# A change to a kernel

A Trainium2 kernel in Tile for eight cores. Each change is traced through the code before it is run; then its result is given, and at the end why.

## The inputs

From the reference program:

~~~python
kernel_name = 'mk_flamingo_gated_d2_seqx_r4_d0dbe0'
~~~

The reference program's inputs, by name, type and shape, before any split over the cores:

~~~text
x: bfloat16 [4, 512, 512]
ctx_512: bfloat16 [4, 512, 128]
g_xattn: bfloat16 [2]
g_ffn: bfloat16 [2]
L0_ffn_w_gate: bfloat16 [512, 8]
L0_ffn_w_gate_up: bfloat16 [8, 512, 512]
L0_ffn_w_down: bfloat16 [8, 256, 512]
L0_ffn_w_sh_gate_up: bfloat16 [512, 2048]
L0_ffn_w_sh_down: bfloat16 [1024, 512]
L1_ffn_gate_w: bfloat16 [512, 32]
L1_ffn_wg: bfloat16 [32, 512, 192]
L1_ffn_wu: bfloat16 [32, 512, 192]
L1_ffn_wd: bfloat16 [32, 192, 512]
L1_ffn_sg: bfloat16 [512, 384]
L1_ffn_su: bfloat16 [512, 384]
L1_ffn_sd: bfloat16 [384, 512]
~~~

## The kernel

This version passes the check below.

~~~python
from concourse import mybir
import concourse.bass as bass
from concourse.masks import make_identity
ACT = mybir.ActivationFunctionType
ALU = mybir.AluOpType
AX = mybir.AxisListType
BF = mybir.dt.bfloat16
F32 = mybir.dt.float32
HF = mybir.dt.float16
T = 128
NP = 2
NS = 11
def input_shard_spec():
    return {
        "x": (("core_a", "core_b"), "hbm", None),
        "ctx_512": (("core_a", "core_b"), None, None),
    }
def kernel(tc, ins, outs):
    nc = tc.nc
    mm = nc.tensor.matmul
    from contextlib import ExitStack
    with ExitStack() as es:
        wp = es.enter_context(tc.sbuf_pool(name="wp", bufs=1))
        cp = es.enter_context(tc.sbuf_pool(name="cp", bufs=1))
        kp = es.enter_context(tc.sbuf_pool(name="kp", bufs=2))
        ps = es.enter_context(tc.psum_pool(name="ps", bufs=1))
        es2 = ExitStack()
        ps2 = es2.enter_context(tc.psum_pool(name="ps2", bufs=1))
        x = ins["x"].rearrange("b s f -> (b s) f")
        ctx = ins["ctx_512"].rearrange("b s f -> (b s) f")
        ctxs = cp.tile([128, 4, 128], BF, name="ctxs")
        nc.sync.dma_start(out=ctxs[:], in_=ctx.rearrange("(k p) f -> p k f", p=128))
        xin = cp.tile([128, NP, 512], BF, name="xin", tag="xin")
        nc.scalar.dma_start(out=xin[:], in_=x.rearrange("(t p) f -> p t f", p=128))
        gat = cp.tile([128, 4], BF, name="gat")
        nc.scalar.dma_start(out=gat[:, 0:2], in_=ins["g_xattn"][:].partition_broadcast(128))
        nc.scalar.dma_start(out=gat[:, 2:4], in_=ins["g_ffn"][:].partition_broadcast(128))
        wr0 = cp.tile([128, 4, 8], BF, name="wr0")
        nc.scalar.dma_start(out=wr0[:], in_=ins["L0_ffn_w_gate"].rearrange("(p k) e -> p k e", k=4))
        wr1 = cp.tile([128, 4, 32], BF, name="wr1")
        nc.scalar.dma_start(out=wr1[:], in_=ins["L1_ffn_gate_w"].rearrange("(p k) e -> p k e", k=4))
        def load_l0():
            slots = []
            for e in range(8):
                w = wp.tile([128, 4608], BF, name=f"L0_{e}", tag=f"P{NS - 8 + e}")
                slots.append(w)
            gu0 = [w[:, 0:2048].rearrange("p (k f) -> p k f", k=4) for w in slots]
            wd0 = [w[:, 2048:3072].rearrange("p (j f) -> p j f", j=2) for w in slots]
            sgu = [[slots[2 * k + h][:, 3072:4096] for h in range(2)] for k in range(4)]
            sd0 = [w[:, 4096:4608] for w in slots]
            shg = ins["L0_ffn_w_sh_gate_up"].rearrange("(p k) f -> p k f", k=4)
            for e in range(8):
                nc.sync.dma_start(out=slots[e][:, 3072:4096], in_=shg[:, e // 2, 1024 * (e % 2):1024 * (e % 2) + 1024])
            for e in range(8):
                nc.sync.dma_start(out=sd0[e], in_=ins["L0_ffn_w_sh_down"][128 * e:128 * e + 128, :])
            for e in range(8):
                nc.sync.dma_start(out=gu0[e], in_=ins["L0_ffn_w_gate_up"][e].rearrange("(p k) f -> p k f", k=4))
                nc.sync.dma_start(out=wd0[e], in_=ins["L0_ffn_w_down"][e].rearrange("(j p) h -> p j h", p=128))
            W.update(gu0=gu0, wd0=wd0, sgu=sgu, sd0=sd0)
        def load_l1():
            sg1 = wp.tile([128, 4, 384], BF, name="sg1")
            su1 = wp.tile([128, 4, 384], BF, name="su1")
            sd1 = wp.tile([128, 3, 512], BF, name="sd1")
            nc.sync.dma_start(out=sg1[:], in_=ins["L1_ffn_sg"].rearrange("(p k) f -> p k f", k=4))
            nc.sync.dma_start(out=su1[:], in_=ins["L1_ffn_su"].rearrange("(p k) f -> p k f", k=4))
            nc.sync.dma_start(out=sd1[:], in_=ins["L1_ffn_sd"].rearrange("(j p) h -> p j h", p=128))
            wg1, wu1, wd1 = [], [], []
            for q in range(16):
                w = wp.tile([128, 4608], BF, name=f"L1_{q}", tag=f"P{q % NS}")
                g = w[:, 0:1536].rearrange("p (k z f) -> p k z f", z=2, k=4)
                u = w[:, 1536:3072].rearrange("p (k z f) -> p k z f", z=2, k=4)
                d = w[:, 3072:4608].rearrange("p (j h) -> p j h", j=3)
                wg1.append(w[:, 0:1536].rearrange("p (k f) -> p k f", k=4))
                wu1.append(w[:, 1536:3072].rearrange("p (k f) -> p k f", k=4))
                wd1.append(d)
                for z in range(2):
                    nc.sync.dma_start(out=g[:, :, z], in_=ins["L1_ffn_wg"][2 * q + z].rearrange("(p k) f -> p k f", k=4))
                    nc.sync.dma_start(out=u[:, :, z], in_=ins["L1_ffn_wu"][2 * q + z].rearrange("(p k) f -> p k f", k=4))
                nc.sync.dma_start(out=d, in_=ins["L1_ffn_wd"][2 * q:2 * q + 2].rearrange("z f h -> (z f) h").rearrange("(j p) h -> p j h", p=128))
            W.update(sg1=sg1, su1=su1, sd1=sd1, wg1=wg1, wu1=wu1, wd1=wd1)
        W = {}
        load_l0()
        load_l1()
        ET = mybir.EngineType
        G = nc.gpsimd
        idb = cp.tile([128, 128], BF, name="idb")
        make_identity(nc, idb[:])
        msk = cp.tile([128, 8], F32, name="msk")
        G.memset(msk[:], 1.0)
        G.affine_select(msk[:], msk[:], pattern=[[-16, 8]], compare_op=ALU.is_ge, fill=0.0, base=0, channel_multiplier=1)
        G.affine_select(msk[:], msk[:], pattern=[[16, 8]], compare_op=ALU.is_ge, fill=0.0, base=15, channel_multiplier=-1)
        idh = cp.tile([128, 128], HF, name="idh")
        G.tensor_copy(idh[:], idb[:])
        mhalf = cp.tile([128, 1], F32, name="mhalf")
        G.memset(mhalf[:], -0.5)
        V = cp.tile([128, 4, 8, 32], BF, name="V")
        G.memset(V[:], 1.0)
        ones = kp.tile([128, 128], BF, name="ones", tag="kT0", bufs=1)
        G.memset(ones[:], 1.0)
        econ = cp.tile([128, 1], F32, name="econ")
        G.memset(econ[:], 2.718281828459045)
        mone = cp.tile([128, 1], F32, name="mone")
        G.memset(mone[:], -1.0)
        xsafe = []
        for t in range(NP):
            xsafe.append(cp.tile([128, 512], F32, name=f"xsafe{t}"))
            G.memset(xsafe[t][:], 0.0)
        tg = cp.tile([128, 4], F32, name="tg")
        idf = cp.tile([128, 128], F32, name="idf")
        wr0f = cp.tile([128, 4, 8], F32, name="wr0f")
        wr1f = cp.tile([128, 4, 32], F32, name="wr1f")
        KT = cp.tile([128, 8, 512], BF, name="KT")
        kT = kp.tile([128, 512], BF, name="kT", tag="a", bufs=3)
        nbi = cp.tile([128, 1], mybir.dt.int32, name="nbi")
        def prepare_keys():
            kn = ps2.tile([128, 4, 128], BF, name="kn", tag="g", bufs=3)
            for k in range(4):
                nc.tensor.transpose(kn[:, k, :], ctxs[:, k, :], idb[:])
            nc.vector.tensor_copy(kT[:], kn[:].rearrange("p k f -> p (k f)"))
        def key_mask(vs):
            for v in vs:
                nc.vector.tensor_scalar(KT[:, v, :], kT[:], msk[:, v:v + 1], None, op0=ALU.mult)
        def check_keys():
            sq = kp.tile([128, 512], F32, name="sq", tag="xf", bufs=1)
            cf = ctxs[:].rearrange("p k f -> p (k f)")
            nc.vector.tensor_tensor(sq[:], cf, cf, op=ALU.mult)
            nk = kp.tile([128, 32], F32, name="nk")
            nc.vector.reduce_sum(nk[:], sq[:].rearrange("p (v d) -> p v d", d=16), axis=AX.X)
            nm1 = kp.tile([128, 1], F32, name="nm1")
            nc.vector.reduce_max(nm1[:], nk[:], axis=AX.X)
            big = kp.tile([128, 1], BF, name="big")
            nc.vector.tensor_scalar(big[:], nm1[:], 200.0, None, op0=ALU.is_gt)
            yield 0, 0
            yield 0, 3.0
            nbig = ps2.tile([128, 1], F32, name="nbig", tag="S", bufs=3)
            mm(nbig[:], ones[:], big[:], start=True, stop=True)
            nc.vector.tensor_copy(nbi[:], nbig[:])
            unsafe.append(nc.values_load(nbi[0:1, 0:1], engines=(ET.Pool,), min_val=0, max_val=128))
            with tc.If(unsafe[0] != 0):
                safe_attention(0, 0, xn0)
        flags = {}
        cbs0 = {}
        owner = [None]
        spawned = []
        def until(f):
            while f not in flags:
                yield 0, 0.3
        joint = []
        pvd = ps.tile([128, 512], F32, name="pvd", tag="pv", bufs=1)
        x32 = []
        stt = {}
        def reset():
            flags.clear()
            x32[:] = [xin[:, t, :] for t in range(NP)]
        reset()
        def stats(t, lo=0, hi=4, x=None):
            x = x32[t] if x is None else x
            if lo == 0:
                stt[t] = kp.tile([128, 4, 6], F32, name="st", tag=f"st{t}")
            for c in range(lo, hi):
                nc.vector.bn_stats(stt[t][:, c, :], x[:, 128 * c:128 * c + 128])
        def layernorm(t, dt=HF):
            mv = kp.tile([128, 2], F32, name="mv")
            nc.vector.bn_aggr(mv[:], stt[t][:])
            ve = kp.tile([128, 1], F32, name="ve")
            nc.vector.tensor_scalar_add(ve[:], mv[:, 1:2], 1e-5)
            rs = kp.tile([128, 1], F32, name="rs")
            nc.gpsimd.tensor_tensor(rs[:], ve[:], mhalf[:], op=ALU.pow)
            yield 0, 1.3, 1
            xn = kp.tile([128, 512], HF, name="xn") if dt == HF else cp.tile([128, 512], F32, name="xnf")
            xo, xi = xn[:], x32[t][:]
            if dt == HF:
                xo = xn[:].rearrange("p (g v d) -> p v g d", g=4, v=8)
                xi = xi.rearrange("p (v g d) -> p v g d", g=4, v=8)
            nc.vector.tensor_scalar(xo, xi, mv[:, 0:1], rs[:], op0=ALU.subtract, op1=ALU.mult)
            yield 0, 0.8, 1
            return xn
        def transposed32(xn, dst):
            pt = ps2.tile([128, 4, 128], F32, name="ptf", tag="S", bufs=3)
            for c in range(4):
                nc.tensor.transpose(pt[:, c, :], xn[:, c::4], idf[:])
            xf = kp.tile([128, 4, 128], F32, name="xf", tag="xf", bufs=1)
            nc.vector.tensor_copy(dst, pt[:])
            nc.vector.tensor_copy(xf[:], pt[:])
            return xf
        def transposed(xn, strided):
            pt = ps2.tile([128, 4, 128], HF, name="pt", tag="S", bufs=3)
            for c in range(4):
                src = xn[:, c::4] if strided else xn[:, 128 * c:128 * c + 128]
                nc.tensor.transpose(pt[:, c, :], src, idh[:])
            xT = kp.tile([128, 4, 128], HF, name="xT")
            nc.vector.tensor_copy(xT[:], pt[:])
            return xT
        def safe_attention(L, t, xn):
            P = nc.gpsimd
            prod = cp.tile([128, 64, 16], F32, name="prod", tag="every1")
            sc = kp.tile([128, 512], F32, name="sc", bufs=1)
            kb = kp.tile([128, 64, 16], BF, name="kb", bufs=1)
            ob = kp.tile([128, 16], F32, name="sob", bufs=1)
            one = kp.tile([128, 1], F32, name="sone", bufs=1)
            flat = prod[:].rearrange("p k d -> p (k d)")
            def keys(k, v):
                P.dma_start(out=kb[:], in_=ctx[64 * k:64 * k + 64, 16 * v:16 * v + 16].partition_broadcast(128))
            def fold(op):
                P.tensor_copy(flat[:, 0:512], sc[:])
                n = 256
                while n:
                    a, b = flat[:, 0:n], flat[:, n:2 * n]
                    if op == ALU.max:
                        P.tensor_tensor(b, b, a, op=ALU.subtract)
                        P.tensor_scalar(b, b, 0.0, None, op0=ALU.max)
                    P.tensor_tensor(a, a, b, op=ALU.add)
                    n //= 2
            for v in range(8):
                for g in range(4):
                    q = xn[:, 128 * g + 16 * v:128 * g + 16 * v + 16].unsqueeze(1).broadcast_to([128, 64, 16])
                    for k in range(8):
                        keys(k, v)
                        P.tensor_tensor(prod[:], kb[:], q, op=ALU.mult)
                        for n in (8, 4, 2):
                            P.tensor_tensor(prod[:, :, 0:n], prod[:, :, 0:n], prod[:, :, n:2 * n], op=ALU.add)
                        P.tensor_tensor(sc[:, 64 * k:64 * k + 64], prod[:, :, 0], prod[:, :, 1], op=ALU.add)
                    fold(ALU.max)
                    P.tensor_scalar(sc[:], sc[:], flat[:, 0:1], 0.25, op0=ALU.subtract, op1=ALU.mult)
                    P.tensor_tensor(sc[:], econ[:].broadcast_to([128, 512]), sc[:], op=ALU.pow)
                    fold(ALU.add)
                    P.tensor_tensor(one[:], flat[:, 0:1], mone[:], op=ALU.pow)
                    P.tensor_tensor(one[:], one[:], tg[:, L:L + 1], op=ALU.mult)
                    P.memset(ob[:], 0.0)
                    for k in range(8):
                        keys(k, v)
                        P.tensor_tensor(prod[:], kb[:], sc[:, 64 * k:64 * k + 64].unsqueeze(2).broadcast_to([128, 64, 16]), op=ALU.mult)
                        n = 32
                        while n:
                            P.tensor_tensor(prod[:, 0:n, :], prod[:, 0:n, :], prod[:, n:2 * n, :], op=ALU.add)
                            n //= 2
                        P.tensor_tensor(ob[:], ob[:], prod[:, 0, :], op=ALU.add)
                    P.tensor_scalar(ob[:], ob[:], one[:], None, op0=ALU.mult)
                    h = 16 * (4 * v + g)
                    P.tensor_tensor(xsafe[t][:, h:h + 16], ob[:], x32[t][:, h:h + 16], op=ALU.add)
        def attention(L, t, go=None, done=None, pre=None, den=2):
            if pre is not None:
                qT, xn = pre
            else:
                xn = yield from layernorm(t)
                with tc.If(unsafe[0] != 0):
                    safe_attention(L, t, xn)
                qT = transposed(xn, False)
                yield 0.3, 0.5
            while go is not None and go not in flags:
                yield 0, 0.3
            pend = []
            skip = [0]
            xnew = kp.tile([128, 512], F32, name=f"x32_{t}", tag=f"x32_{t}")
            def pv_step(p):
                v, kt, e, pv = p
                for g in range(4):
                    mm(pv[:, 4 * (v % 2) + g, 0:17], e[:, g, :], V[:, kt, v, 0:17],
                       start=(v % 2 == 0 and kt == 0 and g == 0),
                       stop=(v % 2 == 1 and kt == 3 and g == 3), skip_group_check=True)
                if kt == 3 and v % 2 == 1:
                    c = v // 2
                    rec = kp.tile([128, 8], F32, name="rec")
                    ov = kp.tile([128, 8, 17], F32, name="ov")
                    if c < 3:
                        nc.vector.tensor_copy(ov[:], pv[:, :, 0:17])
                    else:
                        ov = pv
                    nc.vector.reciprocal(rec[:], ov[:, :, 16])
                    tmp = kp.tile([128, 8, 16], F32, name="tmp")
                    nc.vector.scalar_tensor_tensor(tmp[:], ov[:, :, 0:16], tg[:, L:L + 1],
                                                   rec[:].unsqueeze(2).broadcast_to([128, 8, 16]), op0=ALU.mult, op1=ALU.mult)
                    xs = slice(128 * c, 128 * c + 128)
                    nc.vector.tensor_tensor(xnew[:, xs], x32[t][:, xs], tmp[:].rearrange("p h d -> p (h d)"), op=ALU.add)
                    nc.vector.copy_predicated(xnew[:, xs], nbi[:].broadcast_to([128, 128]), xsafe[t][:, xs])
                    stats(t, c, c + 1, xnew)
                    skip[0] = 2
            for v in range(8):
                if v == 5:
                    flags["half"] = 1
                pv = pvd[:, 256 * (v // 2 % 2):256 * (v // 2 % 2) + 256].rearrange("p (h d) -> p h d", h=8)
                for kt in range(4):
                    S = ps2.tile([128, 4, T], F32, name="S", tag="S", bufs=3)
                    mm(S[:].rearrange("p g t -> p (g t)"), KT[:, v, kt * 128:kt * 128 + 128],
                       qT[:].rearrange("p g t -> p (g t)"), start=True, stop=True)
                    e = kp.tile([128, 4, T], BF, name="e", tag="e", bufs=5)
                    nc.scalar.activation(e[:], S[:], ACT.Exp, scale=0.25)
                    if owner[0] is None:
                        owner[0] = (L, t)
                    skip[0] -= 1
                    for _ in range(2):
                        if len(pend) >= 2 and owner[0] == (L, t) and skip[0] <= 0:
                            pv_step(pend.pop(0))
                    pend.append((v, kt, e, pv))
                    yield 0.37, 0.3 * (kt % den == den - 1), 1
            if done:
                flags[done] = 1
            yield 0, 0.6, 1
            while owner[0] not in (None, (L, t)):
                yield 0, 0.2, 1
            for p in pend:
                pv_step(p)
            owner[0] = None
            x32[t] = xnew
            yield 0.3, 2.0, 1
        def router0(t, xT):
            lg = ps2.tile([128, 8], F32, name="lg", tag="S", bufs=3)
            for k in range(4):
                mm(lg[:], xT[:, k, :], wr0f[:, k, :], start=(k == 0), stop=(k == 3))
            l = kp.tile([128, 8], F32, name="l")
            nc.scalar.copy(l[:], lg[:])
            yield 0.4, 1.0, 1
            m8 = kp.tile([128, 8], F32, name="m8")
            nc.vector.max(m8[:], l[:])
            nm = kp.tile([128, 1], F32, name="nm")
            nc.vector.tensor_scalar_mul(nm[:], m8[:, 0:1], -1.0)
            ex = kp.tile([128, 8], F32, name="ex")
            nc.scalar.activation(ex[:], l[:], ACT.Exp, bias=nm[:])
            yield 0, 1.5, 1
            em = kp.tile([128, 8], F32, name="em")
            sm = kp.tile([128, 1], F32, name="sm")
            nc.vector.scalar_tensor_tensor(em[:], l[:], m8[:, 1:2], ex[:], op0=ALU.is_ge, op1=ALU.mult, accum_out=sm[:])
            rr = kp.tile([128, 1], F32, name="rr")
            nc.vector.reciprocal(rr[:], sm[:])
            cb = kp.tile([128, 8], HF, name="cb")
            nc.vector.tensor_scalar_mul(cb[:], em[:], rr[:])
            for h in range(2):
                if h == 0:
                    yield 0, 1.5, 1
                pc = ps2.tile([128, 4, T], F32, name="pc", tag="S", bufs=3)
                for e in range(4):
                    mm(pc[:, e, :], cb[:, 4 * h + e:4 * h + e + 1].broadcast_to([128, 128]), idh[:], start=True, stop=True)
                nc.scalar.copy(cbs0[t][:, 4 * h:4 * h + 4, :], pc[:])
                yield 0.27, 0.4, 1
            flags[f"cb{t}"] = 1
        def router1(t, xT):
            lg = ps2.tile([128, 32], F32, name="lg", tag="S", bufs=3)
            for k in range(4):
                mm(lg[:], xT[:, k, :], wr1f[:, k, :], start=(k == 0), stop=(k == 3))
            l = kp.tile([128, 32], F32, name="l1")
            nc.scalar.copy(l[:], lg[:])
            th = kp.tile([128, 32], F32, name="th1")
            nc.scalar.activation(th[:], lg[:], ACT.Tanh, scale=0.5)
            yield 0.4, 1.0, 1
            m8 = kp.tile([128, 8], F32, name="m8")
            nc.vector.max(m8[:], l[:])
            nc.vector.tensor_scalar(th[:], th[:], 0.5, 0.5, op0=ALU.mult, op1=ALU.add)
            em = kp.tile([128, 32], F32, name="em1")
            sm = kp.tile([128, 1], F32, name="sm")
            nc.vector.scalar_tensor_tensor(em[:], l[:], m8[:, 5:6], th[:], op0=ALU.is_ge, op1=ALU.mult, accum_out=sm[:])
            nc.vector.tensor_scalar_add(sm[:], sm[:], 1e-20)
            rr = kp.tile([128, 1], F32, name="rr")
            nc.vector.reciprocal(rr[:], sm[:])
            cb = kp.tile([128, 32], HF, name="cb1")
            nc.vector.tensor_scalar_mul(cb[:], em[:], rr[:])
            for h in range(8):
                if h == 0:
                    yield 0, 1.5, 1
                pc = ps2.tile([128, 4, T], F32, name="pc", tag="S", bufs=3)
                for e in range(4):
                    mm(pc[:, e, :], cb[:, 4 * h + e:4 * h + e + 1].broadcast_to([128, 128]), idh[:], start=True, stop=True)
                nc.scalar.copy(cbs1[:, 4 * h:4 * h + 4, t, :], pc[:])
                flags[f"cr{t}{h}"] = 1
                yield 0.27, 0.2, 1
            flags[f"cr{t}"] = 1
        def silu_mul(gu, cbs, keep=False):
            n, w = gu.shape[1], gu.shape[3]
            th = kp.tile([128, n, w], F32, name="th", tag="th")
            nc.scalar.activation(th[:], gu[:, :, 0, :], ACT.Tanh, scale=0.5)
            nc.vector.scalar_tensor_tensor(th[:], th[:], 1.0, gu[:, :, 0, :], op0=ALU.add, op1=ALU.mult)
            a = kp.tile([128, n, w], HF, name="a", tag="al" if keep else "a", bufs=7 if keep else 3)
            nc.vector.scalar_tensor_tensor(a[:], th[:], 0.5, gu[:, :, 1, :], op0=ALU.mult, op1=ALU.mult)
            if isinstance(cbs, list):
                for m, parts in enumerate(cbs):
                    for lo, hi, c in parts:
                        nc.vector.tensor_tensor(a[lo:hi, m], a[lo:hi, m], c[lo:hi], op=ALU.mult)
            elif cbs is not None:
                nc.vector.tensor_tensor(a[:], a[:], cbs, op=ALU.mult)
            return a
        def pipeline(units):
            gus, acts = {}, {}
            N = len(units)
            for n in range(N + 2):
                first = True
                if n < N:
                    gen = units[n][0]()
                    while True:
                        try:
                            y = next(gen)
                        except StopIteration as ex:
                            gus[n] = ex.value
                            break
                        if first and 1 <= n:
                            acts[n - 1] = silu_mul(gus.pop(n - 1), *units[n - 1][1:2], *units[n - 1][3:])
                            first = False
                        yield y
                elif n == N:
                    acts[n - 1] = silu_mul(gus.pop(n - 1), *units[n - 1][1:2], *units[n - 1][3:])
                if n >= 2:
                    yield from units[n - 2][2](acts.pop(n - 2))
        def ffn0(t, go=None):
            xn = yield from layernorm(t, F32)
            xT = kp.tile([128, 4, 128], HF, name="xT")
            xf = transposed32(xn, xT[:])
            yield 1.1, 0.7, 1
            cbs0[t] = cbs = kp.tile([128, 8, T], HF, name="cbs", bufs=2)
            spawned.append(router0(t, xf))
            acc = []
            def accum(*a, **k):
                if not acc:
                    acc.append(ps.tile([128, 512], F32, name="acc", tag="acc", bufs=1))
                mm(acc[0][:], *a, **k)
            def shared(grp):
                def gu_fn():
                    if go and grp == 1:
                        yield from until(go)
                    gu = ps2.tile([128, 2, 2, T], F32, name="gu", tag="g", bufs=3)
                    for m in range(2):
                        for z in range(2):
                            for k in range(4):
                                lw = W["sgu"][k][z][:, (2 * grp + m) * 128:(2 * grp + m) * 128 + 128]
                                mm(gu[:, m, z, :], lw, xT[:, k, :], start=(k == 0), stop=(k == 3))
                        yield 0.53, 0
                    return gu
                def down(a):
                    for m in range(2):
                        accum(a[:, m, :], W["sd0"][2 * grp + m], start=(grp == 0 and m == 0), stop=False)
                    yield 0.53, 0
                return gu_fn, None, down
            def routed(e):
                def gu_fn():
                    yield from until(f"cb{t}")
                    gu = ps2.tile([128, 2, 2, T], F32, name="gu", tag="g", bufs=3)
                    for m in range(2):
                        for z in range(2):
                            for k in range(4):
                                lw = W["gu0"][e][:, k, 256 * z + m * 128:256 * z + m * 128 + 128]
                                mm(gu[:, m, z, :], lw, xT[:, k, :], start=(k == 0), stop=(k == 3))
                        yield 0.53, 0
                    return gu
                def down(a):
                    for m in range(2):
                        accum(a[:, m, :], W["wd0"][e][:, m, :], start=False, stop=(e == 7 and m == 1))
                    yield 0.53, 0
                return gu_fn, cbs[:, e, :].unsqueeze(1).broadcast_to([128, 2, T]), down
            yield from pipeline([shared(g) for g in range(4)] + [routed(e) for e in range(8)])
            nc.vector.scalar_tensor_tensor(x32[t][:], acc[0][:], tg[:, 2:3], x32[t][:], op0=ALU.mult, op1=ALU.add)
            stats(t)
            yield 0, 2.4, 1
        xT2 = kp.tile([128, 4, 2, T], HF, name="xT2", bufs=1)
        cbs1 = cp.tile([128, 32, 2, T], HF, name="cbs1")
        accs = {}
        accn = {0: 0, 1: 0}
        def f1_group(q, js, ts, late=None):
            wid = len(ts) * T
            xs = [xT2[:, k, ts[0]:ts[-1] + 1] for k in range(4)]
            def gu_fn():
                if q is None and js == [2]:
                    yield from until("f01")
                if q is not None:
                    for t in ts:
                        yield from until(f"cr{t}{q // 2}")
                if joint:
                    gu = joint[0].tile([128, 4, 2, T], F32, name="gu", tag="G", bufs=2)
                else:
                    gu = ps2.tile([128, 2, 2, T], F32, name="gu", tag="g", bufs=3)
                gu = gu[:, 0:len(js), :, 0:wid]
                for n, j in enumerate(js):
                    for z in range(2):
                        for k in range(4):
                            w = ((W["sg1"], W["su1"]) if q is None else (W["wg1"][q], W["wu1"][q]))[z]
                            mm(gu[:, n, z, :], w[:, k, 128 * j:128 * j + 128], xs[k], start=(k == 0), stop=(k == 3))
                    yield 0.53 * len(ts), 0
                return gu
            def down(a):
                if late is not None:
                    late.extend((a[:, n, :], W["wd1"][q][:, j, :]) for n, j in enumerate(js))
                    return
                for n, j in enumerate(js):
                    wd = W["sd1"][:, j, :] if q is None else W["wd1"][q][:, j, :]
                    for m, t in enumerate(ts):
                        accn[t] += 1
                        if t == 0:
                            if t not in accs:
                                accs[t] = ps.tile([128, 512], F32, name="acc0", tag="acc", bufs=1)
                            mm(accs[t][:], a[:, n, m * T:m * T + T], wd, start=(accn[t] == 1), stop=(accn[t] == 51))
                        else:
                            if t not in accs:
                                accs[t] = [ps.tile([128, 256], F32, name="acc1a", tag="pv", bufs=1),
                                           joint[0].tile([128, 256], F32, name="acc1b", tag="acc1b", bufs=1)]
                            for h in range(2):
                                mm(accs[t][h][:], a[:, n, :], wd[:, 256 * h:256 * h + 256], start=(accn[t] == 1), stop=False)
                    if accn[ts[0]] == 51 and ts == [0]:
                        fin(0)
                yield 0.27 * len(ts) * len(js), 0
            cb = None
            if q is not None:
                ca, cc = [cbs1[:, 2 * q + z, ts[0]:ts[-1] + 1].rearrange("p t f -> p (t f)") for z in range(2)]
                cb = [((0, 128, ca),), ((0, 64, ca), (64, 128, cc)), ((0, 128, cc),)]
                cb = [cb[j] for j in js]
            return gu_fn, cb, down, late is not None
        def ffn1_pre(t):
            xn = yield from layernorm(t, F32)
            xf = transposed32(xn, xT2[:, :, t, :])
            yield 1.1, 0.7, 1
            spawned.append(router1(t, xf))
        def fin(t):
            nc.vector.scalar_tensor_tensor(res[t][:], accs[t][:], tg[:, 3:4], x32[t][:], op0=ALU.mult, op1=ALU.add)
        def chain0():
            yield from attention(0, 0, None, "a00", (qT0, xn0))
            yield from ffn0(0)
            flags["f00"] = 1
            yield from attention(1, 0, "a01", "a10", den=3)
            yield from ffn1_pre(0)
            yield from pipeline([f1_group(q, js, [0]) for q in [None] + list(range(QA)) for js in ([0, 1], [2])])
            flags["g0"] = 1
        def chain1():
            yield from until("half")
            yield from attention(0, 1, "a00", "a01")
            yield from ffn0(1, "f00")
            flags["f01"] = 1
            yield from attention(1, 1, "a10")
            yield from ffn1_pre(1)
            yield from until("cr1")
            yield from until("g0")
            late = []
            es2.close()
            joint.append(es.enter_context(tc.psum_pool(name="ps3", bufs=1)))
            yield from pipeline([f1_group(q, [0, 1, 2], [1]) for q in [None] + list(range(NS - 2))]
                                + [f1_group(q, [0, 1, 2], [1], late) for q in range(NS - 2, NS)]
                                + [f1_group(q, [0, 1, 2], [0]) for q in range(NS, 16)]
                                + [f1_group(q, [0, 1, 2], [1], late) for q in range(NS, 16)])
            for h in range(2):
                hs = slice(256 * h, 256 * h + 256)
                for n, (a, wd) in enumerate(late):
                    mm(accs[1][h][:], a, wd[:, hs], start=False, stop=(n == len(late) - 1))
                nc.vector.scalar_tensor_tensor(res[1 + h][:], accs[1][h][:], tg[:, 3:4], x32[1][:, hs], op0=ALU.mult, op1=ALU.add)
            yield 1, 0
        def sched(gens):
            now = 0.0
            st = [[0.0, 0, g] for g in gens]
            while st or spawned:
                while spawned:
                    st.append([now, 1, spawned.pop()])
                ok = [c for c in st if c[0] <= now + 0.1]
                if not ok:
                    now = min(c[0] for c in st)
                    continue
                c = max(ok, key=lambda c: (c[1], -c[0]))
                y = next(c[2], None)
                if y is None:
                    st.remove(c)
                    continue
                now += y[0]
                c[0] = now + y[1]
                c[1] = y[2] if len(y) > 2 else 0
        QA = NS
        res = [cp.tile([128, n], BF, name=f"res{n}_{i}") for i, n in enumerate((512, 256, 256))]
        def drain(g):
            while True:
                try:
                    next(g)
                except StopIteration as ex:
                    return ex.value
        with tc.manual_schedule(engines={ET.PE, ET.Activation, ET.DVE}):
            nc.scalar.activation(tg[:], msk[:, 0:4], ACT.Exp)
            prepare_keys()
            key_mask([0])
            stats(0)
            xn0 = drain(layernorm(0))
            qT0 = transposed(xn0, False)
            nc.vector.tensor_copy(V[:, :, :, 0:16], ctxs[:].rearrange("p k (v d) -> p k v d", v=8))
            key_mask([1, 2])
            unsafe = []
            ck = check_keys()
            next(ck)
            spawned.append(ck)
            key_mask([3, 4, 5, 6, 7])
            nc.scalar.activation(tg[:], gat[:], ACT.Tanh)
            nc.vector.tensor_copy(idf[:], idb[:])
            nc.vector.tensor_copy(wr0f[:], wr0[:])
            nc.vector.tensor_copy(wr1f[:], wr1[:])
            stats(1)
            sched([chain0(), chain1()])
        ev = [cp.tile([128, 8, n], BF, name=f"every{i}", tag=("KT", "every1", "every2")[i]) for i, n in enumerate((512, 256, 256))]
        o = outs[0].rearrange("b s f -> (b s) f").rearrange("(r t p) f -> t p r f", r=8, t=NP)
        where = [(0, slice(0, 512)), (1, slice(0, 256)), (1, slice(256, 512))]
        with tc.collective(replica_groups=[list(range(8))], shared_outs=[e[:] for e in ev], sems=3) as cc:
            for i in range(3):
                cc.remote_dma_broadcast_einops(ev[i][:], res[i][:], remote_sem=cc.sems[i], repeat="R p f -> S p R f")
            for i in range(3):
                cc.wait_inc(cc.sems[i], 16, acquire=[ev[i][:]])
        for i, (t, fs) in enumerate(where):
            for h in range(4 if i == 0 else 2):
                n = 2 if i == 0 else 4
                eng = nc.sync if h % 2 == 0 else nc.scalar
                eng.dma_start(out=o[t, :, n * h:n * h + n, fs], in_=ev[i][:, n * h:n * h + n])
~~~

## The check

Each version is built for the chip and then run in the instruction-level simulator with its race detector on. The run must end, and the outputs must be finite and agree with the reference within bounds. A version can fail by a data race, a semaphore race, a deadlock, NaN or inf, wrong values, a read of memory that it has not written, or a refusal by the build. The simulator fills memory that was never written with NaN and refuses most reads of bytes that still belong to an earlier tile. Tile gives a tile its slot at its first write; tiles of one tag take their slots in the order in which the code first writes them, while other ready work may be reordered; a deadlock over slots is found when the kernel is built.

## Change 1, to the kernel above

~~~diff
--- before.py
+++ after.py
@@ -57,16 +57,18 @@
                 nc.sync.dma_start(out=gu0[e], in_=ins["L0_ffn_w_gate_up"][e].rearrange("(p k) f -> p k f", k=4))
                 nc.sync.dma_start(out=wd0[e], in_=ins["L0_ffn_w_down"][e].rearrange("(j p) h -> p j h", p=128))
             W.update(gu0=gu0, wd0=wd0, sgu=sgu, sd0=sd0)
-        def load_l1():
+        wg1, wu1, wd1 = [], [], []
+        def load_s1():
             sg1 = wp.tile([128, 4, 384], BF, name="sg1")
             su1 = wp.tile([128, 4, 384], BF, name="su1")
             sd1 = wp.tile([128, 3, 512], BF, name="sd1")
             nc.sync.dma_start(out=sg1[:], in_=ins["L1_ffn_sg"].rearrange("(p k) f -> p k f", k=4))
             nc.sync.dma_start(out=su1[:], in_=ins["L1_ffn_su"].rearrange("(p k) f -> p k f", k=4))
             nc.sync.dma_start(out=sd1[:], in_=ins["L1_ffn_sd"].rearrange("(j p) h -> p j h", p=128))
-            wg1, wu1, wd1 = [], [], []
-            for q in range(16):
-                w = wp.tile([128, 4608], BF, name=f"L1_{q}", tag=f"P{q % NS}")
+            W.update(sg1=sg1, su1=su1, sd1=sd1)
+        def load_l1(qs):
+            for q in qs:
+                w = wp.tile([128, 4608], BF, name=f"L1_{q}", tag=f"P{q % (NS + 1)}")
                 g = w[:, 0:1536].rearrange("p (k z f) -> p k z f", z=2, k=4)
                 u = w[:, 1536:3072].rearrange("p (k z f) -> p k z f", z=2, k=4)
                 d = w[:, 3072:4608].rearrange("p (j h) -> p j h", j=3)
@@ -77,10 +79,11 @@
                     nc.sync.dma_start(out=g[:, :, z], in_=ins["L1_ffn_wg"][2 * q + z].rearrange("(p k) f -> p k f", k=4))
                     nc.sync.dma_start(out=u[:, :, z], in_=ins["L1_ffn_wu"][2 * q + z].rearrange("(p k) f -> p k f", k=4))
                 nc.sync.dma_start(out=d, in_=ins["L1_ffn_wd"][2 * q:2 * q + 2].rearrange("z f h -> (z f) h").rearrange("(j p) h -> p j h", p=128))
-            W.update(sg1=sg1, su1=su1, sd1=sd1, wg1=wg1, wu1=wu1, wd1=wd1)
+            W.update(wg1=wg1, wu1=wu1, wd1=wd1)
         W = {}
         load_l0()
-        load_l1()
+        load_s1()
+        load_l1(range(NS))
         ET = mybir.EngineType
         G = nc.gpsimd
         idb = cp.tile([128, 128], BF, name="idb")
@@ -109,7 +112,8 @@
         idf = cp.tile([128, 128], F32, name="idf")
         wr0f = cp.tile([128, 4, 8], F32, name="wr0f")
         wr1f = cp.tile([128, 4, 32], F32, name="wr1f")
-        KT = cp.tile([128, 8, 512], BF, name="KT")
+        KT = wp.tile([128, 4608], BF, name="KT", tag=f"P{NS}")[:, 0:4096].rearrange("p (v f) -> p v f", v=8)
+        load_l1(range(NS, 16))
         kT = kp.tile([128, 512], BF, name="kT", tag="a", bufs=3)
         nbi = cp.tile([128, 1], mybir.dt.int32, name="nbi")
         def prepare_keys():
@@ -512,7 +516,7 @@
             flags["f00"] = 1
             yield from attention(1, 0, "a01", "a10", den=3)
             yield from ffn1_pre(0)
-            yield from pipeline([f1_group(q, js, [0]) for q in [None] + list(range(QA)) for js in ([0, 1], [2])])
+            yield from pipeline([f1_group(q, js, [0]) for q in [None] + list(range(NS + 1)) for js in ([0, 1], [2])])
             flags["g0"] = 1
         def chain1():
             yield from until("half")
@@ -527,9 +531,9 @@
             es2.close()
             joint.append(es.enter_context(tc.psum_pool(name="ps3", bufs=1)))
             yield from pipeline([f1_group(q, [0, 1, 2], [1]) for q in [None] + list(range(NS - 2))]
-                                + [f1_group(q, [0, 1, 2], [1], late) for q in range(NS - 2, NS)]
-                                + [f1_group(q, [0, 1, 2], [0]) for q in range(NS, 16)]
-                                + [f1_group(q, [0, 1, 2], [1], late) for q in range(NS, 16)])
+                                + [f1_group(q, [0, 1, 2], [1], late) for q in range(NS - 2, NS + 1)]
+                                + [f1_group(q, [0, 1, 2], [0]) for q in range(NS + 1, 16)]
+                                + [f1_group(q, [0, 1, 2], [1], late) for q in range(NS + 1, 16)])
             for h in range(2):
                 hs = slice(256 * h, 256 * h + 256)
                 for n, (a, wd) in enumerate(late):
@@ -554,7 +558,6 @@
                 now += y[0]
                 c[0] = now + y[1]
                 c[1] = y[2] if len(y) > 2 else 0
-        QA = NS
         res = [cp.tile([128, n], BF, name=f"res{n}_{i}") for i, n in enumerate((512, 256, 256))]
         def drain(g):
             while True:
@@ -582,14 +585,15 @@
             nc.vector.tensor_copy(wr1f[:], wr1[:])
             stats(1)
             sched([chain0(), chain1()])
-        ev = [cp.tile([128, 8, n], BF, name=f"every{i}", tag=("KT", "every1", "every2")[i]) for i, n in enumerate((512, 256, 256))]
+        ev = [wp.tile([128, 4608], BF, name=f"every{i}", tag=f"P{5 + i}")[:, 0:8 * n].rearrange("p (r f) -> p r f", r=8)
+              for i, n in enumerate((512, 256, 256))]
         o = outs[0].rearrange("b s f -> (b s) f").rearrange("(r t p) f -> t p r f", r=8, t=NP)
         where = [(0, slice(0, 512)), (1, slice(0, 256)), (1, slice(256, 512))]
-        with tc.collective(replica_groups=[list(range(8))], shared_outs=[e[:] for e in ev], sems=3) as cc:
+        with tc.collective(replica_groups=[list(range(8))], shared_outs=ev, sems=3) as cc:
             for i in range(3):
-                cc.remote_dma_broadcast_einops(ev[i][:], res[i][:], remote_sem=cc.sems[i], repeat="R p f -> S p R f")
+                cc.remote_dma_broadcast_einops(ev[i], res[i][:], remote_sem=cc.sems[i], repeat="R p f -> S p R f")
             for i in range(3):
-                cc.wait_inc(cc.sems[i], 16, acquire=[ev[i][:]])
+                cc.wait_inc(cc.sems[i], 16, acquire=[ev[i]])
         for i, (t, fs) in enumerate(where):
             for h in range(4 if i == 0 else 2):
                 n = 2 if i == 0 else 4
~~~

### Trace

**Step 1. The diff, hunk by hunk.**
- Loader hunk 1: `load_s1` takes over `sg1`, `su1`, `sd1`. `load_l1(qs)` takes a range, and its tag becomes `P{q % (NS + 1)}`, that is q % 12.
- Loader hunk 2: `W.update` is split, and the calls become `load_s1()` and `load_l1(range(NS))`.
- `KT` moves from `cp` to `wp`, tag `P11`, [128, 4608] viewed as [128, 8, 512]. `load_l1(range(NS, 16))` follows at once.
- `chain0`: routed groups run over q = 0..11 instead of 0..10.
- `chain1`: late groups are now q = 9..11 and 12..15, and the t = 0 remainder is q = 12..15.
- `QA` is removed.
- `ev` moves to `wp`, tags `P5`, `P6`, `P7`, and is passed as a view.

**Step 2. Space.** The `P` tags grow from 11 to 12 slots of 4608 × 2 = 9216 bytes, so +9216. `KT` leaves `cp`: 8 × 512 × 2 = 8192 bytes. Tag `every2` leaves: 8 × 256 × 2 = 4096 bytes. Tag `every1` stays, because `prod` uses it (64 × 16 × 4 = 4096). The net change is −3072 bytes per partition, so the pool does not overflow.

**Step 3. Tag map.** `L0_e` uses `P{NS - 8 + e}`, so P3..P10. `L1_0`..`L1_10` use P0..P10. `L1_11` uses P11, together with `KT`. `L1_12`..`L1_15` use P0..P3. `every0..2` use P5..P7, after `L1_5..7`. Pool `wp` has `bufs=1`, so each tag holds one live tile.

**Step 4. Accumulation counts.** For t = 0, `chain0` runs None and q = 0..11: 13 × 3 = 39. The joint pipeline adds q = 12..15: 12. The total is 51, which matches `stop=(accn[t] == 51)` and the `fin(0)` test. For t = 1, None and q = 0..8 give 30 direct products, and late groups q = 9..15 give 21, again 51 products. Late activations are 3 + 4 = 7, equal to `bufs=7` on tag `al`.

**Step 5. Do late groups keep a weight slot that a later load needs?** Late entries hold `wd1` of q = 9..15, in slots P9, P10, P11, P0..P3. The successors in P0..P3 are the late tiles themselves, replacing `L1_0..3`, whose last reads are the non-late groups of t = 1. Those come earlier in the joint pipeline than q = 12. P5..P7 go to `ev` only after `L1_5..7`, which are non-late too. This does not conflict.

**Step 6. Names.** `wg1`, `wu1`, `wd1` are created before the loaders, and both calls append in order of q, so index q is correct. `QA` has no remaining use in the printed code: `chain0` now says `range(NS + 1)`. `ev[i]` is sliced in the output loop as `ev[i][:, n * h:n * h + n]`, which suits a three-dimensional view. `KT[:, v, :]` in `key_mask` and `KT[:, v, kt * 128:kt * 128 + 128]` in the matmul suit theirs.

**Step 7. Would q = 11 on the tensor queue come before the last reader of KT, if KT held P11 first?** `chain0` reaches q = 11 after 12 blocks of about 5 yields, near 60 yields. It is held at the None `[2]` group by `until("f01")`. After that flag, attention(1, 1) takes 32 steps at priority 1, with a 0.3 delay after each odd `kt`, which admits about 16 filler steps, plus roughly 5 during its layernorm and transpose. By then `chain0` is around q = 3 to 5. Under that assumption the tensor order is KT's last read, then q = 11. The assumption itself, that `KT` holds P11 first, remains to be tested.

**Step 8. Which tile of tag P11 is written first?** The lines stand thus:
`KT = wp.tile([128, 4608], BF, name="KT", tag=f"P{NS}")[:, 0:4096]...`
`load_l1(range(NS, 16))`
The first line makes a tile and a view; it writes nothing. The second runs immediately. On its first trip q = 11, and 11 % 12 = 11, so the tag is P11, and it issues `nc.sync.dma_start(out=g[:, :, z], ...)`. That is a write to `L1_11`.

The first write to `KT` is in `key_mask`: `nc.vector.tensor_scalar(KT[:, v, :], kT[:], ...)`. It is only a definition at that place in the code. The first call, `key_mask([0])`, is inside `with tc.manual_schedule(...)`, hundreds of lines later. No memset of `KT` stands in between.

A slot is given at the first write, and tiles of one tag are first written in the order in which the code writes them. So P11 goes to `L1_11` first and to `KT` second. The position of the `tile()` call does not reserve it.

**Step 9. Following the slot.** `KT` can take P11 only when `L1_11` is released, which depends on all accessors of `L1_11`. These include the q = 11 group of `chain0` (`W["wg1"][q]`, `W["wu1"][q]`, `W["wd1"][q]`) and the late products at the end of `chain1`, which read `W["wd1"][11]`.

The q = 11 matmuls need `xT2` from `ffn1_pre(0)`, which follows attention(1, 0), which follows `ffn0(0)` and attention(0, 0). Attention(0, 0) has `mm(S..., KT[:, v, ...], qT..., start=True, stop=True)` at its first step, which needs `KT` written. The cycle is: `key_mask([0])` waits for the release of `L1_11`; that waits for the q = 11 matmuls; those wait for the S matmuls; those wait for `key_mask([0])`.

**Step 10. Can reordering break it?** The tensor, activation and vector engines are under `manual_schedule`, and even free ordering leaves a true data dependence: q = 11's input derives from attention's output. Delaying the `L1_11` DMA does not help, since first writes of one tag keep code order. With `bufs=1` there is no second slot.

**Step 11. Do the other tags have the same inversion?** In P0..P3 the writes of `L1_0..3` are issued by `load_l1(range(NS))` before `L1_12..15`. In P3..P10, `load_l0()` writes precede `load_l1`. In P5..P7 `ev` comes at the end. Only P11 is inverted.

**Step 12. Weighing.** Counts, space and the other slots hold. The P11 inversion holds on every schedule, and it is met when slots are assigned, before any data moves. The forecast is a deadlock over slot P11, found when the kernel is built.

Verdict before the run: it deadlocks (chance of passing: 4 in 100).

### Result

The version deadlocked.

~~~text
concourse.bass_interp.DeadlockException: Deadlock detected!
Tile L1_3_184 (needed by I-185, InstDMACopy from kernel.py::79) is waiting for a slot of tag 'P3' of pool 'wp' (bufs=1); all of that tag's slots are held by L0_0_120.
Tile L1_4_190 (needed by I-191, InstDMACopy from kernel.py::79) is waiting for a slot of tag 'P4' of pool 'wp' (bufs=1); all of that tag's slots are held by L0_1_121.
Tile L1_5_196 (needed by I-197, InstDMACopy from kernel.py::79) is waiting for a slot of tag 'P5' of pool 'wp' (bufs=1); all of that tag's slots are held by L0_2_122.
Tile L1_6_202 (needed by I-203, InstDMACopy from kernel.py::79) is waiting for a slot of tag 'P6' of pool 'wp' (bufs=1); all of that tag's slots are held by L0_3_123.
Tile L1_7_208 (needed by I-209, InstDMACopy from kernel.py::79) is waiting for a slot of tag 'P7' of pool 'wp' (bufs=1); all of that tag's slots are held by L0_4_124.
Tile L1_8_214 (needed by I-215, InstDMACopy from kernel.py::79) is waiting for a slot of tag 'P8' of pool 'wp' (bufs=1); all of that tag's slots are held by L0_5_125.
Tile L1_9_220 (needed by I-221, InstDMACopy from kernel.py::79) is waiting for a slot of tag 'P9' of pool 'wp' (bufs=1); all of that tag's slots are held by L0_6_126.
Tile L1_10_226 (needed by I-227, InstDMACopy from kernel.py::79) is waiting for a slot of tag 'P10' of pool 'wp' (bufs=1); all of that tag's slots are held by L0_7_127.
Tile KT_261 (needed by I-309, InstTensorScalarPtr from kernel.py::126) is waiting for a slot of tag 'P11' of pool 'wp' (bufs=1); all of that tag's slots are held by L1_11_262.
If the tiles on a line above must be live at the same time, raise bufs= for their tag or give some of them another tag.
Core 0, ins I-287, InstDMACopy from kernel.py::79 deadlocked waiting for instruction I-185, InstDMACopy from kernel.py::79 to start in instruction I-287
Core 0, ins I-288, InstDMACopy from kernel.py::80 deadlocked waiting for instruction I-185, InstDMACopy from kernel.py::79 to start in instruction I-288
[cut]
~~~

## Trying a fix

Steps 8 and 9 found this fault. The message's KT_261, needed by I-309 of key_mask, waits for P11, held by L1_11_262. The P3 to P10 lines are ordinary successors of L0_0 to L0_7, stalled behind it. The load of q = 11 must be written after key_mask.

~~~diff
--- before.py
+++ after.py
@@ -114,5 +114,4 @@
         wr1f = cp.tile([128, 4, 32], F32, name="wr1f")
         KT = wp.tile([128, 4608], BF, name="KT", tag=f"P{NS}")[:, 0:4096].rearrange("p (v f) -> p v f", v=8)
-        load_l1(range(NS, 16))
         kT = kp.tile([128, 512], BF, name="kT", tag="a", bufs=3)
         nbi = cp.tile([128, 1], mybir.dt.int32, name="nbi")
@@ -580,4 +579,5 @@
             spawned.append(ck)
             key_mask([3, 4, 5, 6, 7])
+            load_l1(range(NS, 16))
             nc.scalar.activation(tg[:], gat[:], ACT.Tanh)
             nc.vector.tensor_copy(idf[:], idb[:])
~~~

KT is now first written before L1_11, so P11 passes from KT to L1_11 after the last S matmul. Step 7 puts q = 11 on the tensor queue behind that read, and the weight lists are complete before sched starts. Slots and space totals stay unchanged. The remaining risks are the DMAs traced inside manual_schedule, whose engines exclude the sync queue, and the shared_outs views of ev, which the first fault kept from being simulated. Chance of passing: 85 in 100.

The patched version passed the check.

The run confirms that `KT` before `L1_11` on `P11` removes the deadlock, and that the sync DMAs traced under `manual_schedule` and the `ev` views pass the check; the patched version was not run on a chip. The patch cures the fault for the check and keeps the whole change except for where the loads of five weight tiles, q = 11 to 15, are written. "must be written after key_mask" is too strong: one write to `KT` suffices, so directly after `key_mask([0])` is another place.

## Why change 1 failed

The deciding rule is stated with the check: a slot is given at first write, and tiles of one tag are first written in code order. Making a tile or a view of it takes no slot. Before the change, `KT` had a tag in `cp` that only `every0` shared, at the end, so it shared no slot with a prefetched weight tile.

On a chip. The build stops while the instructions are being ordered, so no program exists and nothing reaches a chip.

The trace in hindsight. Steps 8 and 9 decided it, by setting the `tile()` line against the DMA on the very next line and by closing the cycle. For `P3` to `P10` the message bears step 11 out: the `L0` tiles hold the slots and the `L1` tiles follow them.

Recounted: −3072 bytes, 39 + 12 = 51 products for t = 0, 30 + 21 = 51 for t = 1, seven late activations. The patched version keeps these and passes, so the doubts over space, late slots and `ev` are settled for the simulator. Step 7's place of q = 3 to 5 is an estimate that no run measured; the pass shows only that q = 11 behind `KT` closes no cycle.

To carry over. When a change makes two tiles share a single-slot tag, find the first instruction that writes each tile and compare those positions, not the `tile()` calls. If any use of the tile written first depends on the other tile, the build deadlocks.
